# A change to a kernel

A Trainium2 kernel in raw Bass. Each change is traced through the code before it is run; then its result is given, and at the end why.

## The inputs

The reference program's inputs, by name, type and shape:

~~~text
x: float32 [64, 32, 256]
ctx_1024: float32 [64, 257, 256]
mask_Bx1xSxS2_bf0: bool [64, 1, 32, 257]
L0_xattn_q_w: float32 [256, 256]
L0_xattn_q_b: float32 [256]
L0_xattn_k_w: float32 [256, 256]
L0_xattn_k_b: float32 [256]
L0_xattn_v_w: float32 [256, 256]
L0_xattn_v_b: float32 [256]
L0_xattn_o_w: float32 [256, 256]
L0_xattn_o_b: float32 [256]
L0_attn_Wq: float32 [256, 256]
L0_attn_bq: float32 [256]
L0_attn_Wk: float32 [256, 256]
L0_attn_bk: float32 [256]
L0_attn_Wv: float32 [256, 256]
L0_attn_bv: float32 [256]
L0_attn_Wo: float32 [256, 256]
L0_attn_bo: float32 [256]
L0_ffn_weight: float8_e4m3fn [256, 256]
L0_ffn_weight_scale: float32 []
L0_ffn_bias: float32 [256]
L1_xattn_w_q: float32 [256, 256]
L1_xattn_b_q: float32 [256]
L1_xattn_w_k: float32 [256, 256]
L1_xattn_b_k: float32 [256]
L1_xattn_w_v: float32 [256, 256]
L1_xattn_b_v: float32 [256]
L1_xattn_w_o: float32 [256, 256]
L1_xattn_b_o: float32 [256]
L1_attn_gate_w1: float32 [256, 64]
L1_attn_gate_b1: float32 [64]
L1_attn_gate_w2: float32 [64, 32]
L1_attn_gate_b2: float32 [32]
L1_attn_U_w: float32 [256, 32]
L1_attn_V_w: float32 [256, 32]
L1_attn_conv_w: float32 [256, 3]
L1_attn_out_w: float32 [32, 256]
L1_attn_out_b: float32 [256]
L1_ffn_router_w: float32 [256, 8]
L1_ffn_router_b: float32 [8]
L1_ffn_sw1: float32 [256, 512]
L1_ffn_sb1: float32 [512]
L1_ffn_sw2: float32 [512, 256]
L1_ffn_sb2: float32 [256]
L1_ffn_rw1: float32 [8, 256, 512]
L1_ffn_rb1: float32 [8, 512]
L1_ffn_rw2: float32 [8, 512, 256]
L1_ffn_rb2: float32 [8, 256]
~~~

## The kernel

This version passes the check below. Parts that the changes do not touch are left out, as marked.

~~~python
from contextlib import ExitStack
import numpy as np
import concourse.bass as bass
from concourse import mybir
F32 = mybir.dt.float32
F32R = mybir.dt.float32r
BF16 = mybir.dt.bfloat16
I32 = mybir.dt.int32
U8 = mybir.dt.uint8
FP8 = mybir.dt.float8e4
ALU = mybir.AluOpType
ACT = mybir.ActivationFunctionType
AX = mybir.AxisListType
B, S, D = 64, 32, 256
SK = 257
SP = SK + SK % 2
P = 128
NT = B * S // P
BT = P // S
H, DH = 16, 16
# ... lines 21 to 27 stand in the diff
E, HID = 8, 512
HM = HID // P
TG = 4
TOP = 2
SLOTS = (TOP * B * S + E * (P - 1)) // P
# ... lines 33 to 36 left out
def build(nc, a):
    with ExitStack() as ctx:
        def sb(name, shape, dt=F32):
            return ctx.enter_context(nc.sbuf_tensor(name, shape, dt))
        def sem(name):
            return ctx.enter_context(nc.semaphore(name))
        x1_weights = ctx.enter_context(ExitStack())
        def x1_sb(name, shape, dt=F32):
            return x1_weights.enter_context(nc.sbuf_tensor(name, shape, dt, side="right"))
        class Scratch(ExitStack):
            def __call__(self, name, shape, dt=F32):
                return self.enter_context(nc.sbuf_tensor(name, shape, dt))
        psum = ctx.enter_context(nc.psum_tensor("psum", [P, 8, 512], F32))
        x = sb("x", [P, NT, D])
        ln_rstd = sb("ln_rstd", [P, NT])
        ident = sb("ident", [P, P])
# ... lines 53 to 64 left out
        def hold(eng, semaphore, count):
            if eng not in passed:
                passed[eng] = sem(f"passed_{len(passed)}")
            eng.wait_ge(semaphore, count)
            eng.sem_inc(passed[eng], 1)
        def link(dve, ins, n=1):
# ... lines 71 to 82 left out
        def pool_rstd(pool, stats, count, g):
# ... lines 84 to 88 left out
            own = slice(g * U, (g + 1) * U)
# ... lines 90 to 236 left out
        def small_scalar(act):
            nc.scalar.preload_act_table(ACT.Exp)
            act.wait_ge(sm_zeroed, 2)
            def step(n, live):
                if live(0):
# ... lines 242 to 247 left out
                    nc.scalar.activation(sm_xn[:, u, :], x[:, r, :], ACT.Identity, bias=ln_shift[:, r:r + 1],
                                         scale=ln_rstd[:, r:r + 1]).then_inc(sm["norm_ready"], 1)
# ... lines 250 to 256 left out
                if live(1):
# ... lines 258 to 261 left out
                    nc.scalar.activation(sm_v[:, u, :, 0:DH], psum[:, V, 0:D].rearrange("p (h d) -> p h d", d=DH),
                                         ACT.Copy).then_inc(sm["v_ready"], 1)
                if live(4):
# ... lines 265 to 268 left out
                    nc.scalar.activation(sm_oT[:, u, :, :].rearrange("p k s -> p (k s)"), psum[:, OUT, 0:D],
                                         ACT.Copy).then_inc(sm["oT_ready"], 1)
                if live(2):
# ... lines 272 to 281 stand in the diff
        def small_vector(dve):
            def bias(c):
                dve.wait_ge(c.bias_product, 1)
                dve.wait_ge(c.weights_loaded, 16 * 3)
# ... lines 286 to 379 left out
        def small_bias(eng, c):
# ... lines 381 to 385 left out
            low = slice(2 * S, P)
# ... lines 387 to 393 left out
        def small_pool(pool):
# ... lines 395 to 401 left out
            for t in range(len(smalls) * NT):
# ... lines 403 to 406 left out
                nc.gpsimd.tensor_tensor(x[:, r, :], x[:, r, :], c.b_o[:], ALU.add).then_inc(sm["x_biased"], 1)
                if t == 8:
                    small_bias(nc.gpsimd, smalls[1])
                if t >= 10 and t % U == 2 and (t - 10) // U < NT // U + 2:
                    g = (t - 10) // U
# ... lines 412 to 420 stand in the diff
        f8_bits = sb("f8_bits", [P, KC * D], U8)
        f8_w = sb("f8_w", [P, KC, D], BF16)
        f8 = {s: sem(f"ffn0_{s}") for s in (
            "weights_loaded", "w_ready", "norm_ready", "amax_ready", "scale_ready", "inv_ready", "scaled", "exponent_ready",
# ... lines 425 to 448 left out
        def ffn_magic(dve, i):
# ... lines 450 to 455 left out
            for u in range(U):
                dve.wait_ge(f8["exponent_ready"], U * i + u + 1)
                nc.vector.tensor_scalar(f8_magic[:, u, :], f8_magic[:, u, :], 2.0 ** -6, 1.5 * 2.0 ** 20, ALU.max,
                                        ALU.mult).then_inc(f8["magic_ready"], 1)
        def ffn_outputs(dve, i):
            dve.wait_ge(f8["total_ready"], i + 1)
            for u in range(U):
                t = U * i + u
                dve.wait_ge(f8["out_done"], U * i + 2 * (u // 2 + 1))
                dve.wait_ge(f8["x_biased"], t + 1)
                nc.vector.scalar_tensor_tensor(out=x[:, t, :], in0=fed(u), scalar=f8_total[:, i % 2, u:u + 1],
                                               in1=x[:, t, :], op0=ALU.mult, op1=ALU.add).then_inc(f8["x_updated"], 1)
# ... lines 468 to 474 stand in the diff
                if i > 0:
                    ffn_magic(dve, i)
# ... lines 477 to 479 left out
                for u in range(U):
                    dve.wait_ge(f8["added"], U * i + u + 1)
                    nc.vector.tensor_tensor(f8_q[:, u, :], f8_xn[:, i % 2, u, :], f8_magic[:, u, :], ALU.subtract).then_inc(f8["q_ready"], 1)
# ... lines 483 to 497 left out
                    nc.gpsimd.tensor_tensor(x[:, t, :], x[:, t, :], f8_bias[:], ALU.add).then_inc(f8["x_biased"], 1)
# ... lines 499 to 502 left out
        def ffn_tensor(pe, i):
# ... lines 504 to 513 left out
            for v in range(PAIRS):
# ... lines 515 to 517 left out
                for u in range(2 * v, 2 * v + 2):
                    for k in range(KC):
                        mm = nc.tensor.matmul(fed(u), f8_qT[:, u, k, :], f8_w[:, k, :], start=(k == 0), stop=(k == KC - 1),
                                              skip_group_check=True)
                mm.then_inc(f8["out_done"], 2)
        def ffn_normalise(act, i):
            group_ready(act, "ffn0", i)
            for u in range(U):
                t = U * i + u
                nc.scalar.activation(f8_xn[:, i % 2, u, :], x[:, t, :], ACT.Identity, bias=ln_shift[:, t:t + 1],
                                     scale=ln_rstd[:, t:t + 1]).then_inc(f8["norm_ready"], 1)
        def ffn_scalar(act):
            def scale(i):
                act.wait_ge(f8["inv_ready"], i + 1)
                for u in range(U):
                    v = f8_xn[:, i % 2, u, :]
# ... lines 534 to 540 stand in the diff
                for v in range(PAIRS):
                    act.wait_ge(f8["qT_done"], U * i + 2 * v + 2)
                    if i > 0:
                        act.wait_ge(f8["out_done"], U * (i - 1) + 2 * v + 2)
                    nc.scalar.activation(f8_qT[:, 2 * v:2 * v + 2, :, :].rearrange("p u k s -> p (u k s)"),
                                         psum[:, v, :].bitcast(BF16)[:, 0:2 * D], ACT.Copy).then_inc(f8["qT_ready"], 2)
# ... lines 547 to 561 left out
        x1_wv = x1_sb("x1_wv", [P, KC, D])
        x1_wo = x1_sb("x1_wo", [P, KC, D])
        x1_bq = x1_sb("x1_bq", [P, KC])
        x1_bk = x1_sb("x1_bk", [P, KC])
# ... lines 566 to 610 stand in the diff
                    pe.wait_ge(x1["xT_ready"], PAIRS * (i - 1) + v + 1)
                for n in range(2):
# ... lines 613 to 616 left out
            pe.wait_ge(x1["xT_ready"], PAIRS * (i + 1))
# ... lines 618 to 626 left out
        def queries_normalise(act, i):
# ... lines 628 to 630 left out
            for u in range(U):
                t = U * i + u
                nc.scalar.activation(x1_xn[:, u, :], x[:, t, :], ACT.Identity, bias=ln_shift[:, t:t + 1],
                                     scale=ln_rstd[:, t:t + 1]).then_inc(x1["norm_ready"], 1)
        def queries_scalar(act, i):
            if i > 0:
                act.wait_ge(x1["q_done"], KC * i)
            for v in range(PAIRS):
                act.wait_ge(x1["xT_done"], PAIRS * i + v + 1)
                nc.scalar.activation(x1_xT[:, :, v * 2 * P:(v + 1) * 2 * P].rearrange("p k (u s) -> p k u s", u=2),
                                     psum[:, 4 + v, :].rearrange("p (u k s) -> p k u s", u=2, k=KC), ACT.Copy).then_inc(x1["xT_ready"], 1)
            for m in range(KC):
                act.wait_ge(x1["q_done"], KC * i + m + 1)
                nc.scalar.activation(x1_qT[:, m, i * U * P:(i + 1) * U * P], psum[:, 6 + m, :], ACT.Identity,
                                     bias=x1_bq[:, m:m + 1]).then_inc(x1["q_ready"], 1)
        def context_high(act, t, par, k):
            act.wait_ge(x1["ctx_loaded"], 16 * (t + 1))
            nc.scalar.activation(x1_cs[par][0][:, k, :], x1_ctx[:, k, :], ACT.Copy).then_inc(x1["ctx_high"], 1)
# ... lines 649 to 673 stand in the diff
                    tile(t, t % 2, t > 0, t < NT, t < NT - 1)
                return
            tile(0, 0, False, True, True)
            with eng.Fori(0, (NT - 2) // 2) as i:
# ... lines 678 to 681 left out
        def exact(out, pairs, first, last, **kw):
            for n, (v, w) in enumerate(pairs):
                mm = nc.tensor.matmul(out, v, w, start=(first and n == 0), stop=(last and n == len(pairs) - 1), **kw)
            return mm
        def parts(v, w):
            return ((v[0], w[0]), (v[0], w[1]), (v[1], w[0]))
# ... lines 688 to 739 stand in the diff
                    pe.wait_ge(x1["max_ready"], J * t + G * b)
                for m in range(KC):
                    for rg in range(G):
                        rows = slice(32 * rg, 32 * rg + 32)
                        mm = nc.tensor.matmul(psum[2 * S * m:2 * S * (m + 1), 2 + rg, 0:SK], x1_qs[rows, par, m, b, :],
                                              x1_k[rows, b % 2, m, 0:SK], start=True, stop=True, skip_group_check=True)
# ... lines 746 to 794 stand in the diff
                    mix_turn(pe, 0)
                tile(t, *rest)
# ... lines 797 to 823 stand in the diff
                        context_high(act, t + 1, 1 - par, b)
                    if after and b == 2:
# ... lines 826 to 845 stand in the diff
                        if b == 0:
                            dve.wait_ge(x1["mask_ready"], 1 + t + 1)
                        hold(dve, x1["scores_done"], BT * t + b + 1)
                        for rg in range(G):
                            n = column(b, rg)
                            if before or b > 0:
                                hold(dve, x1["exp_ready"], J * t + G * (b - 1) + rg + 1)
# ... lines 853 to 895 stand in the diff
                nc.gpsimd.tensor_tensor(low[:], w[:], high[:].bitcast(F32), ALU.subtract).then_inc(x1["w_split"], 1)
        def x1_context(eng, t, par):
            high, low = x1_cs[par]
            eng.wait_ge(x1["ctx_high"], KC * (t + 1))
            eng.tensor_tensor(low[:], x1_ctx[:], high[:].bitcast(F32), ALU.subtract).then_inc(x1["ctx_split"], 1)
        def x1_queries(pool, t, par):
            if isinstance(t, int) and t == 0:
                pool.wait_ge(tables_loaded, 16 * 3)
                pool.wait_ge(x1["q_ready"], KC)
            for half in range(2):
                for m in range(KC):
                    ins = nc.gpsimd.tensor_tensor(x1_qs[:, par, m, :, half * S:(half + 1) * S],
# ... lines 908 to 928 stand in the diff
                    x1_context(pool, t + 1, 1 - par)
                    x1_queries(pool, t + 1, 1 - par)
# ... lines 931 to 938 stand in the diff
            x1_tiles(pool, tile)
        on_u, on_v = slice(GH, GH + R), slice(GH + R, GH + 2 * R)
# ... lines 941 to 954 left out
        def mix_vector(dve):
# ... lines 956 to 959 left out
            def convolve(i):
                dve.wait_ge(mx["xT_ready"], U * (i + 1))
                for n, (j, to, source) in enumerate(((0, slice(1, S), slice(0, S - 1)), (2, slice(0, S - 1), slice(1, S)))):
                    for k in range(KC):
                        if n > 0:
                            dve.wait_ge(mx["conv_part"], KC * i + k + 1)
                        rows = lambda v: v[i % 2][:, k, :].rearrange("p (b s) -> p b s", s=S)
# ... lines 967 to 1080 left out
                    nc.gpsimd.tensor_tensor(x[:, t, :], x[:, t, :], me_b2[:], ALU.add).then_inc(me["x_biased"], 1)
# ... lines 1082 to 1099 left out
        me_rows = nc.dram_tensor("moe1_rows", (NT * P, D), F32).ap()
# ... lines 1101 to 1446 left out
        def moe_sync(sp):
# ... lines 1448 to 1458 left out
            rows = me_rows.rearrange("(t p) c -> p t c", p=P)
# ... lines 1460 to 1476 left out
        with Scratch() as scratch:
# ... lines 1478 to 1507 left out
            sm_rinv = scratch("sm_rinv", [P, U, H])
            sm_pT = scratch("sm_pT", [P, U, H * S])
# ... lines 1510 to 1516 stand in the diff
            x1_qT = scratch("x1_qT", [P, KC, NT * P])
# ... lines 1518 to 1533 stand in the diff
            mx_gate = scratch("mx_gate", [GH + R, U * P])
            mx_sum = scratch("mx_sum", [GH + R, U * P])
# ... lines 1536 to 1604 left out
        def _(sp):
# ... lines 1606 to 1627 left out
            sp.dma_start(f8_bits[:], a["ffn0_w"]).then_inc(f8["weights_loaded"], 16)
            sp.dma_start(f8_ws[:], a["ffn0_ws"]).then_inc(f8["weights_loaded"], 16)
            sp.dma_start(f8_bias[:], a["ffn0_bias"]).then_inc(f8["weights_loaded"], 16)
            c = small["xattn0"]
            for t in range(U, NT):
# ... lines 1633 to 1639 stand in the diff
                sp.dma_start(dst, a[f"mix1_{src}"]).then_inc(mx["weights_loaded"], 16)
            for dst, src in ((me_ws, "ws"), (me_b1, "b1"), (me_b2, "b2"), (me_rw, "rw"), (me_rb, "rb")):
                sp.dma_start(dst[:], a[f"moe1_{src}"]).then_inc(me["weights_loaded"], 16)
            sp.dma_start(x1_ctx[:], a["ctx"][0]).then_inc(x1["ctx_loaded"], 16)
            sp.dma_start(x1_mask8[:], a["mask"][0]).then_inc(x1["mask_loaded"], 16)
            with sp.Fori(1, NT) as t:
                hold(sp, x1["ctx_split"], t)
                sp.dma_start(x1_ctx[:], a["ctx"][t]).then_inc(x1["ctx_loaded"], 16)
# ... lines 1648 to 1650 left out
        @block.tensor
        def _(pe):
# ... lines 1653 to 1659 stand in the diff
                    queries_tensor(pe, i - 1)
            x1_first_pieces(pe)
# ... lines 1662 to 1668 left out
        def _(act):
# ... lines 1670 to 1689 left out
            slot_scalar(act)
# ... lines 1691 to 1696 stand in the diff
                    nc.vector.bn_stats(bn_out[:, t, :], x[:, t, :]).then_inc(x_stats, 1)
# ... lines 1698 to 1713 left out
        def _(pool):
# ... lines 1715 to 1725 left out
def layout(inputs):
    f = {k: np.asarray(v) for k, v in inputs.items()}
    out = {}
    rows = lambda w: np.ascontiguousarray(w.reshape(KC, P, -1).transpose(1, 0, 2))
    wide = lambda v: np.ascontiguousarray(np.broadcast_to(v.reshape(1, -1), (P, v.size)))
    half = np.array([h * DH + d for h in range(H) for d in list(range(0, DH, 2)) + list(range(1, DH, 2))])
# ... lines 1732 to 1741 stand in the diff
    out["mask"] = np.ascontiguousarray(np.broadcast_to(masks, (NT, L, S, BT, SK))).reshape(NT, P, BT * SK)
    for name, q, k, v, o, perm in (
            ("xattn0", "L0_xattn_q", "L0_xattn_k", "L0_xattn_v", "L0_xattn_o", slice(None)),
# ... lines 1745 to 1753 left out
        out[f"{name}_b_qk"] = wide(np.concatenate([b[0][perm], b[1][perm]]))
        out[f"{name}_b_v"] = np.ascontiguousarray(np.broadcast_to(b[2].reshape(KC, P).T[:, :, None], (P, KC, P)))
        out[f"{name}_b_o"] = wide(b[3])
# ... lines 1757 to 1767 stand in the diff
    out["xattn1_bk"] = np.ascontiguousarray(f["L1_xattn_b_k"].reshape(KC, P).T)
    out["xattn1_bv"] = np.ascontiguousarray(np.broadcast_to(f["L1_xattn_b_v"][by_pair].T[:, :, None], (P, KC, P)))
# ... lines 1770 to 1798 left out
    out["bias_rows"] = (p[:, None] % S + (p[:, None] >= 3 * S) == 0).astype(np.float32)
    freqs = 1.0 / 10000.0 ** (np.arange(DH // 2) / (DH // 2))
    ang = (p % S)[:, None] * freqs[None]
# ... lines 1802 to 1809 stand in the diff
def kernel(**inputs):
# ... lines 1811 to 1821 left out
~~~

## The check

Each version is built for the chip and then run in the instruction-level simulator with its race detector on. The run must end, and the outputs must be finite and agree with the reference within bounds. A version can fail by a data race, a semaphore race, a deadlock, NaN or inf, wrong values, a read of memory that it has not written, or a refusal by the build. The simulator fills memory that was never written with NaN and refuses most reads of bytes that still belong to an earlier tile. The race detector takes semaphore waits and drains, with what follows from them, as order. Queue order serves between TensorE's matmuls and transposes, except in the row-tile case below; on another engine it does not order a compute instruction's write after an earlier compute instruction's read, whatever the distance. It also counts as data races, when nothing orders them, two engines on one PSUM bank and 32-partition quadrant, reads included; two matmuls from different row tiles of one tiling mode into one bank and quadrant; and two Pool instructions in which different Q7 cores both read or both write the same 16 partitions, the cores being counted from each operand's start partition. A wait on an engine's compute instruction covers its earlier compute instructions. Most reads of SBUF or PSUM bytes last written under another tensor's name are refused, padding included.

## Change 1, to the kernel above

~~~diff
--- before.py
+++ after.py
@@ -21,7 +21,6 @@
 G = H // BT
 DO = DH + 1
 L = BT
-LAST = 32
 KC = D // P
 U = 4
 R, GH = 32, 64
@@ -272,10 +271,6 @@
                     t, u = n(2)
                     act.wait_ge(sm["shifted"], t + 1)
                     nc.scalar.activation(sm_p[:, u, :], sm_p[:, u, :], ACT.Exp, scale=DH ** -0.5).then_inc(sm["exp_ready"], 1)
-                if n(0)[0] == 20:
-                    act.wait_ge(x1["weights_loaded"], 16 * 9)
-                    nc.scalar.activation(x1_cls[0][:].rearrange("p k c -> p (k c)"), x1_cl[:].rearrange("p k c -> p (k c)"),
-                                         ACT.Copy).then_inc(x1["last_high"], 1)
                 if n(0)[0] == len(smalls) * NT + 1:
                     ffn_normalise(act, 0)
             steps(4, step)
@@ -412,9 +407,6 @@
                     pool_rstd(pool, sm["stats_ready"], U * (g + 1), g % (NT // U))
                 if t == 20:
                     x1_pool_weights(pool)
-                if t == 23:
-                    pool.wait_ge(x1["last_high"], 1)
-                    nc.gpsimd.tensor_tensor(x1_cls[1][:], x1_cl[:], x1_cls[0][:].bitcast(F32), ALU.subtract).then_inc(x1["last_split"], 1)
         PAIRS = U // 2
         f8_bias = sb("f8_bias", [P, D])
         f8_ws = sb("f8_ws", [P, 1])
@@ -468,7 +460,7 @@
             for u in range(U):
                 row_stats(dve, U * i + u, f8["x_updated"], U * i + u + 1, f8["stats_ready"])
         def ffn_vector(dve):
-            dve.wait_ge(x1["weights_loaded"], 16 * 9)
+            dve.wait_ge(x1["weights_loaded"], 16 * 8)
             dve.wait_ge(x1["bias_product"], 1)
             nc.vector.tensor_tensor(x1_bo[:], psum[:, 6, 0:D], x1_bo[:], ALU.add).then_inc(x1["bias_ready"], 1)
             for i in range(ROUNDS):
@@ -534,7 +526,6 @@
                     nc.scalar.activation(v, v, ACT.Identity, scale=f8_inv[:, u:u + 1]).then_inc(f8["scaled"], 1)
             scale(0)
             ffn_normalise(act, 1)
-            x1_last_scalar(act)
             for i in range(ROUNDS):
                 if i + 1 < ROUNDS:
                     scale(i + 1)
@@ -566,45 +557,24 @@
         x1_bv = x1_sb("x1_bv", [P, KC, P])
         x1_bo = x1_sb("x1_bo", [P, D])
         x1_ctx = x1_sb("x1_ctx", [P, KC, BT * SP])
-        x1_cl = x1_sb("x1_cl", [P, KC, NT * LAST])
-        x1_cls = [x1_sb(f"x1_cl{n}", [P, KC, NT * LAST], F32R) for n in ("h", "l")]
-        x1_vl = x1_sb("x1_vl", [P, NT // U, D])
         x1_mask8 = x1_sb("x1_mask8", [P, BT * SK], U8)
         x1_wks = [x1_sb(f"x1_wk{n}", [P, KC, D], F32R) for n in ("h", "l")]
         x1_wvs = [x1_sb(f"x1_wv{n}", [P, KC, D], F32R) for n in ("h", "l")]
-        row_pick = x1_sb("row_pick", [P, D])
+        row_pick = x1_sb("row_pick", [P, 2])
         half_scale = x1_sb("half_scale", [P, 2])
         x1 = {s: sem(f"xattn1_{s}") for s in (
             "weights_loaded", "bias_product", "bias_ready", "norm_ready", "xT_done", "xT_ready", "q_done", "q_ready",
             "w_split", "ctx_loaded", "ctx_high", "ctx_split", "mask_loaded", "mask_ready",
-            "q_spread", "k0_done", "k1_done", "k0_free", "k1_free", "vT_done", "vT_free", "scores_done",
-            "max_ready", "exp_ready", "pT_ready", "pv_done", "last_done", "vlbd_ready", "rinv_ready", "last_high", "last_split", "vl_done", "vl_ready",
-            "heads_ready", "oT_ready", "x_biased", "stats_ready")}
+            "q_spread", "kv0_done", "kv1_done", "kv0_free", "kv1_free", "scores_done",
+            "max_ready", "exp_ready", "void_ready", "pT_ready", "pv_done", "ones_ready", "rinv_ready", "scaled", "heads_ready", "o_ready", "oT_ready", "x_biased", "stats_ready")}
         J = BT * G
         def x1_bias_product(pe):
-            pe.wait_ge(x1["weights_loaded"], 16 * 9)
+            pe.wait_ge(x1["weights_loaded"], 16 * 8)
             pe.wait_ge(sm["o_ready"], len(smalls) * NT)
             for k in range(KC):
                 mm = nc.tensor.matmul(psum[:, 6, 0:D], x1_bv[:, k, :], x1_wo[:, k, :], start=(k == 0), stop=(k == KC - 1))
             mm.then_inc(x1["bias_product"], 1)
-        def vl_bank(g):
-            return psum[:, 4 + g // 2, g % 2 * D:(g % 2 + 1) * D]
-        def x1_last_values(pe):
-            pe.wait_ge(x1["last_split"], 1)
-            pe.wait_ge(x1["w_split"], 4)
-            for g in range(NT // U):
-                for k in range(KC):
-                    mm = exact(vl_bank(g), parts([c[:, k, g * P:(g + 1) * P] for c in x1_cls], [w[:, k, :] for w in x1_wvs]),
-                               k == 0, k == KC - 1)
-                mm.then_inc(x1["vl_done"], 1)
-        def x1_last_scalar(act):
-            for v in range(PAIRS):
-                act.wait_ge(x1["vl_done"], 2 * (v + 1))
-                nc.scalar.activation(x1_vl[:, 2 * v:2 * v + 2, :].rearrange("p g c -> p (g c)"), psum[:, 4 + v, :],
-                                     ACT.Copy).then_inc(x1["vl_ready"], 2)
         def queries_tensor(pe, i):
-            if i == 0:
-                pe.wait_ge(x1["vl_ready"], NT // U)
             for v in range(PAIRS):
                 pe.wait_ge(x1["norm_ready"], U * i + 2 * v + 2)
                 if i > 0:
@@ -649,25 +619,28 @@
         def mask(act, t, par):
             act.wait_ge(x1["mask_loaded"], 16 * (t + 1))
             nc.scalar.activation(x1_mask[par][:].rearrange("p b s -> p (b s)"), x1_mask8[:], ACT.Copy, scale=-MASKED).then_inc(x1["mask_ready"], 1)
-        PIECES = [("plT", 0, -1), ("k0", 1, 0), ("k1", 1, 0), ("k0", 2, 0), ("k1", 2, 0), ("out", 0, -1),
-                  ("k0", 3, 0), ("k1", 3, 0), ("k0", 0, 1), ("k1", 0, 1)]
-        LEAD = 8
+        PIECES = [("k0", 1, 0), ("k1", 1, 0), ("v0", 1, 0), ("v1", 1, 0),
+                  ("k0", 2, 0), ("k1", 2, 0), ("v0", 2, 0), ("v1", 2, 0), ("o0", 0, -1), ("o1", 0, -1),
+                  ("k0", 3, 0), ("k1", 3, 0), ("v0", 3, 0), ("v1", 3, 0),
+                  ("k0", 0, 1), ("k1", 0, 1), ("v0", 0, 1), ("v1", 0, 1)]
+        LEAD = 14
         CB = BT // 2
-        KB = SK // S
+        KB = SK // S + 1
+        VO = 2 * DH + 1
         def column(b, rg):
             return (rg // CB) * 2 * BT + b * CB + rg % CB
-        def k_bank(n):
+        def kv_bank(n):
             return psum[:, n % 2, :]
         def place(kind, b=0):
             return next(n for n, (k, bb, _) in enumerate(PIECES) if (k, bb) == (kind, b))
-        def k_count(n, t):
+        def kv_count(n, t):
             return len(PIECES) // 2 * (t + 1) + n // 2 - (LEAD // 2 - 1)
-        def k_free(eng, n, t):
-            eng.wait_ge(x1[f"k{n % 2}_free"], k_count(n, t))
-        def k_done(eng, n, t):
-            eng.wait_ge(x1[f"k{n % 2}_done"], k_count(n, t))
-        def k_taken(eng, n, t):
-            eng.wait_ge(x1[f"k{n % 2}_free"], k_count(n, t) + 1)
+        def kv_free(eng, n, t):
+            eng.wait_ge(x1[f"kv{n % 2}_free"], kv_count(n, t))
+        def kv_done(eng, n, t):
+            eng.wait_ge(x1[f"kv{n % 2}_done"], kv_count(n, t))
+        def kv_taken(eng, n, t):
+            eng.wait_ge(x1[f"kv{n % 2}_free"], kv_count(n, t) + 1)
         def x1_tiles(eng, tile):
             if eng in (nc.tensor, nc.gpsimd):
                 for t in range(NT + 1):
@@ -688,52 +661,38 @@
         def x1_first_pieces(pe):
             pe.wait_ge(x1["w_split"], 4)
             for k in range(2):
-                pe.sem_inc(x1[f"k{k}_free"], 1)
-            for n in range(LEAD, len(PIECES)):
+                pe.sem_inc(x1[f"kv{k}_free"], 1)
+            for n in (LEAD, LEAD + 1):
                 x1_piece(pe, n, -1, 1, True)
         def x1_piece(pe, n, t, par, there):
             kind, b, whose = PIECES[n]
-            k_free(pe, n, t)
+            kv_free(pe, n, t)
             if not there:
-                pe.sem_inc(x1[f"k{n % 2}_done"], 1)
-                pe.sem_inc(x1[f"k{n % 2}_free"], 1)
+                pe.sem_inc(x1[f"kv{n % 2}_done"], 1)
+                pe.sem_inc(x1[f"kv{n % 2}_free"], 1)
                 return
-            out = k_bank(n)
-            if kind in ("k0", "k1"):
+            out = kv_bank(n)
+            m = slice(int(kind[1]) * P, int(kind[1]) * P + P)
+            if kind == "k0" and b == 0:
+                pe.wait_ge(x1["ctx_split"], t + 1 + 1)
+            if kind[0] in "kv":
                 ct = x1_cs[(par + 1) % 2 if whose == 1 else par]
-                if kind == "k0" and b == 0:
-                    pe.wait_ge(x1["ctx_split"], t + 1 + 1)
-                m = slice(int(kind[1]) * P, int(kind[1]) * P + P)
                 for k in range(KC):
-                    mm = exact(out[:, 0:SP], parts([w[:, k, m] for w in x1_wks], [c[:, k, b * SP:(b + 1) * SP] for c in ct]),
-                               k == 0, k == KC - 1)
-            elif kind == "plT":
-                pe.wait_ge(x1["exp_ready"], J * t)
-                low = LAST * ((t - 1) % U)
-                mm = nc.tensor.matmul(out[low:low + J, 0:P], x1_p[:, :, SK - 1], ident[:], start=True, stop=True, skip_group_check=True)
-            elif kind == "out":
+                    mm = exact(out[:, 0:SP], parts([w[:, k, m] for w in (x1_wks if kind[0] == "k" else x1_wvs)],
+                                                   [c[:, k, b * SP:(b + 1) * SP] for c in ct]), k == 0, k == KC - 1)
+            else:
                 pe.wait_ge(x1["oT_ready"], t)
                 for k in range(KC):
-                    mm = nc.tensor.matmul(out[:, 0:D], x1_oT[:, k * P:(k + 1) * P], x1_wo[:, k, :],
+                    mm = nc.tensor.matmul(out[:, 0:P], x1_oT[:, k * P:(k + 1) * P], x1_wo[:, k, m],
                                           start=(k == 0), stop=(k == KC - 1))
-            mm.then_inc(x1[f"k{n % 2}_done"], 1)
-        def x1_values_turned(pe, n, ct):
-            b = n % BT
-            if n > 0:
-                pe.wait_ge(x1["vT_free"], n)
-            for m in range(KC):
-                for k in range(KC):
-                    mm = exact(psum[:, 6, m * D:(m + 1) * D], parts([w[:, k, m * P:(m + 1) * P] for w in x1_wvs],
-                                                                   [c[:, k, b * SP:b * SP + D] for c in ct]),
-                               k == 0, k == KC - 1, skip_group_check=True)
-            mm.then_inc(x1["vT_done"], 1)
+            mm.then_inc(x1[f"kv{n % 2}_done"], 1)
         def x1_tensor(pe):
             pe.wait_ge(f8["x_updated"], NT)
             def piece(n, t, par, there):
                 x1_piece(pe, n, t, par, there)
             def scores(t, par, b):
                 for m in range(KC):
-                    k_taken(pe, place(f"k{m}", b), t - (b == 0))
+                    kv_taken(pe, place(f"k{m}", b), t - (b == 0))
                 if b == 0:
                     pe.wait_ge(x1["q_spread"], t + 1)
                 if not (isinstance(t, int) and t + b == 0):
@@ -746,49 +705,38 @@
                 mm.then_inc(x1["scores_done"], 1)
             def values(t, b):
                 i = BT * t + b
-                pe.wait_ge(x1["pT_ready"], 2 * (i + 1))
-                pe.wait_ge(x1["vT_free"], i + 1)
+                for m in range(KC):
+                    kv_taken(pe, place(f"v{m}", b), t - (b == 0))
+                if i == 0:
+                    pe.wait_ge(x1["ones_ready"], 2)
                 if b == 0 and t > 0:
-                    pe.wait_ge(x1["heads_ready"], t)
-                for rg in range(G):
-                    n = column(b, rg)
-                    c, r = rg // CB, rg % CB
+                    pe.wait_ge(x1["heads_ready"], 2 * t)
+                for c in range(2):
+                    pe.wait_ge(x1["pT_ready"], 2 * i + c + 1)
                     for kb in range(KB):
                         for j in range(L):
-                            own = slice(S * j, S * (j + 1))
-                            mm = nc.tensor.matmul(psum[own, 7, n * DH:(n + 1) * DH], x1_pT[own, b % 2, c, r, kb, :],
-                                                  x1_v[own, b % 2, c, kb, r * DH:(r + 1) * DH],
-                                                  start=(b == 0 and rg == 0 and kb == 0), stop=False, skip_group_check=True)
+                            rows = slice(S * j, S * j + (S if kb < KB - 1 else 2))
+                            e = c * BT + b
+                            mm = nc.tensor.matmul(psum[2 * S * (j % 2):2 * S * (j % 2 + 1), 6 + j // 2, e * VO:(e + 1) * VO],
+                                                  x1_pT[rows, b % 2, c, kb, :], x1_v[rows, b % 2, c, kb, :],
+                                                  start=(b + c + kb == 0), stop=False, skip_group_check=True)
                 mm.then_inc(x1["pv_done"], 1)
-            def last_key(t):
-                k_taken(pe, place("plT"), t)
-                pe.wait_ge(x1["pv_done"], BT * t)
-                pe.wait_ge(x1["vlbd_ready"], (t - 1) // U + 1)
-                rows = slice(LAST * ((t - 1) % U), LAST * ((t - 1) % U + 1))
-                for j in range(L):
-                    mm = nc.tensor.matmul(psum[S * j:S * (j + 1), 7, 0:D], x1_plT[rows, j * S:(j + 1) * S], x1_vlbd[rows, (t - 1) // U, j, :],
-                                          start=False, stop=True, skip_group_check=True)
-                mm.then_inc(x1["last_done"], 1)
             def tile(t, par, before, own, after):
                 for b in range(BT):
                     here = own if b < BT - 1 else after
-                    if b == 0:
-                        piece(place("plT"), t, par, before)
                     if own:
                         scores(t, par, b)
+                    for n in (place("k0", (b + 1) % BT), place("k1", (b + 1) % BT)):
+                        piece(n, t, par, here)
                     if b > 0 and own or b == 0 and before:
                         values(t - (b == 0), (b - 1) % BT)
-                    k = place("k0", (b + 1) % BT)
-                    piece(k, t, par, here)
-                    if b == 0 and before:
-                        last_key(t)
-                    piece(k + 1, t, par, here)
-                    if here:
-                        x1_values_turned(pe, BT * t + b + 1, x1_cs[par if b < BT - 1 else 1 - par])
+                    for n in (place("v0", (b + 1) % BT), place("v1", (b + 1) % BT)):
+                        piece(n, t, par, here)
                     if b == 1:
-                        piece(place("out"), t, par, before)
-            pe.wait_ge(x1["q_ready"], KC * NT // U)
-            x1_values_turned(pe, 0, x1_cs[0])
+                        piece(place("o0"), t, par, before)
+                        piece(place("o1"), t, par, before)
+            for n in (LEAD + 2, LEAD + 3):
+                piece(n, -1, 1, True)
             def tile_or_turn(t, *rest):
                 if t == NT:
                     pe.wait_ge(x1["max_ready"], J * NT)
@@ -797,27 +745,24 @@
             x1_tiles(pe, tile_or_turn)
         def x1_scalar(act):
             nc.scalar.preload_act_table(ACT.Exp)
-            def take_keys(b, t):
-                for m in range(KC):
-                    n = place(f"k{m}", b)
-                    k_done(act, n, t)
-                    nc.scalar.activation(x1_k[:, b % 2, m, :], k_bank(n)[:, 0:SP], ACT.Identity,
-                                         bias=x1_bk[:, m:m + 1]).then_inc(x1[f"k{n % 2}_free"], 1)
-            take_keys(0, -1)
+            def take_keys(b, t, m):
+                n = place(f"k{m}", b)
+                kv_done(act, n, t)
+                nc.scalar.activation(x1_k[:, b % 2, m, :], kv_bank(n)[:, 0:SP], ACT.Identity,
+                                     bias=x1_bk[:, m:m + 1]).then_inc(x1[f"kv{n % 2}_free"], 1)
+            for m in range(KC):
+                take_keys(0, -1, m)
             def tile(t, par, before, own, after):
                 for b in range(BT):
-                    if b == 0 and before:
-                        n = place("plT")
-                        k_done(act, n, t)
-                        nc.scalar.activation(x1_plT[:], k_bank(n)[:, 0:P], ACT.Copy).then_inc(x1[f"k{n % 2}_free"], 1)
-                    if own:
-                        for rg in range(G):
-                            n = column(b, rg)
-                            act.wait_ge(x1["max_ready"], J * t + G * b + rg + 1)
-                            nc.scalar.activation(x1_p[:, n, :], x1_s[:, rg, :], ACT.Exp, bias=x1_nmax[:, par, n:n + 1], scale=-1.0,
-                                                 accum_out=x1_sum[:, par, n:n + 1]).then_inc(x1["exp_ready"], 1)
-                    if own if b < BT - 1 else after:
-                        take_keys((b + 1) % BT, t)
+                    for m in range(KC):
+                        if own:
+                            for rg in range(CB * m, CB * (m + 1)):
+                                n = column(b, rg)
+                                act.wait_ge(x1["max_ready"], J * t + G * b + rg + 1)
+                                nc.scalar.activation(x1_p[:, n, 0:SK], x1_s[:, rg, :], ACT.Exp, bias=x1_nmax[:, par, n:n + 1],
+                                                     scale=-1.0).then_inc(x1["exp_ready"], 1)
+                        if own if b < BT - 1 else after:
+                            take_keys((b + 1) % BT, t, m)
                     if not after and own and b == 2:
                         mix_normalise(act, 0)
                     if after and b in (0, 1):
@@ -826,20 +771,25 @@
                         mask(act, t + 1, 1 - par)
             x1_tiles(act, tile)
         def x1_vector(dve):
-            def take_values(t, b):
-                i = BT * t + b
-                dve.wait_ge(x1["vT_done"], i + 1)
+            def take_values(b, t, i):
                 if not (isinstance(i, int) and i < 2):
                     dve.wait_ge(x1["pv_done"], i - 1)
-                nc.vector.transpose(x1_v[:, b % 2].rearrange("p c k r -> p (c k r)"), psum[:, 6, :]).then_inc(x1["vT_free"], 1)
+                for m in range(KC):
+                    n = place(f"v{m}", b)
+                    kv_done(dve, n, t)
+                    nc.vector.transpose(x1_v[:, b % 2, m, :, 0:2 * DH], kv_bank(n)[:, 0:KB * S]).then_inc(x1[f"kv{n % 2}_free"], 1)
             def turn(t, b, c):
                 i = BT * t + b
                 n = column(b, CB * c)
                 hold(dve, x1["exp_ready"], J * t + G * b + CB * (c + 1))
+                if c == 0:
+                    dve.wait_ge(x1["void_ready"], i + 1)
                 if not (isinstance(i, int) and i < 2):
                     dve.wait_ge(x1["pv_done"], i - 1)
-                nc.vector.transpose(x1_pT[:, b % 2, c].rearrange("p r k s -> p r (k s)"), x1_p[:, n:n + CB, 0:KB * S]).then_inc(x1["pT_ready"], 1)
-            take_values(0, 0)
+                nc.vector.transpose(x1_pT[:, b % 2, c].rearrange("p k (r q) -> p r k q", r=CB),
+                                    x1_p[:, n:n + CB, :].rearrange("p r (k s) -> p r k s", s=S)).then_inc(x1["pT_ready"], 1)
+            nc.vector.memset(x1_v[:, :, :, :, 2 * DH:VO].rearrange("p b c k o -> p (b c k o)"), 1.0).then_inc(x1["ones_ready"], 1)
+            take_values(0, -1, 0)
             def tile(t, par, before, own, after):
                 for b in range(BT):
                     if own:
@@ -853,43 +803,50 @@
                             nc.vector.tensor_tensor_reduce(out=x1_s[:, rg, :], in0=psum[:, 2 + rg, 0:SK], in1=x1_mask[par][:, b, :], scale=1.0,
                                                            scalar=-2 * MASKED, op0=ALU.add, op1=ALU.min,
                                                            accum_out=x1_nmax[:, par, n:n + 1]).then_inc(x1["max_ready"], 1)
-                    if b == 0 and before:
-                        dve.wait_ge(x1["exp_ready"], J * t)
-                        nmax, rinv = x1_nmax[:, 1 - par, :], x1_rinv[:]
-                        nc.vector.tensor_scalar(x1_void[:], nmax, 1e10, 0.0, ALU.mult, ALU.mult)
-                        nc.vector.reciprocal(rinv, x1_sum[:, 1 - par, :]).then_inc(x1["rinv_ready"], 1)
-                        dve.wait_ge(x1["rinv_ready"], 2 * t - 1)
-                        nc.vector.tensor_tensor(rinv, rinv, x1_void[:], ALU.add).then_inc(x1["rinv_ready"], 1)
+                        dve.wait_ge(x1["max_ready"], J * t + G * (b + 1))
+                        own_columns = lambda v: v.rearrange("p (c b r) -> p c b r", c=2, b=BT)[:, :, b, :]
+                        nc.vector.tensor_scalar(own_columns(x1_p[:, :, SK]), own_columns(x1_nmax[:, par, :]), 1e10, 0.0, ALU.mult,
+                                                ALU.mult).then_inc(x1["void_ready"], 1)
+                    if b == 1 and before:
+                        dve.wait_ge(x1["o_ready"], t)
+                        nc.vector.transpose(x1_oT[:], x1_o[:]).then_inc(x1["oT_ready"], 1)
                     if own:
                         turn(t, b, 0)
                     if b == 0 and before:
+                        dve.wait_ge(x1["pv_done"], BT * t)
+                        both = psum[:, 6:8, 0:2 * BT * VO].rearrange("p j (n e) -> p j n e", e=VO)
+                        nc.vector.reciprocal(x1_rinv[:].rearrange("p (j n) -> p j n", j=2), both[:, :, :, 2 * DH]).then_inc(x1["rinv_ready"], 1)
+                        dve.wait_ge(x1["rinv_ready"], 2 * t - 1)
+                        nc.vector.tensor_tensor(x1_pick[:], x1_rinv[:].unsqueeze(2).broadcast_to([P, 2 * 2 * BT, 2]),
+                                                row_pick[:].unsqueeze(1).broadcast_to([P, 2 * 2 * BT, 2]), ALU.mult).then_inc(x1["rinv_ready"], 1)
                         dve.wait_ge(x1["rinv_ready"], 2 * t)
-                        dve.wait_ge(x1["last_done"], t)
-                        nc.vector.tensor_tensor(x1_o[:].rearrange("p (n d) -> p n d", d=DH),
-                                                psum[:, 7, 0:D].rearrange("p (n d) -> p n d", d=DH),
-                                                x1_rinv[:].unsqueeze(2).broadcast_to([P, J, DH]), ALU.mult).then_inc(x1["heads_ready"], 1)
-                    if b == 1 and before:
-                        n = place("out")
-                        k_done(dve, n, t)
-                        hold(dve, x1["x_biased"], t)
-                        row = x[:, bass.ds(t - 1, 1), :].rearrange("p o c -> p (o c)")
-                        nc.vector.tensor_tensor(row, k_bank(n)[:, 0:D], row, ALU.add).then_inc(x1[f"k{n % 2}_free"], 1)
+                        if not (isinstance(t, int) and t == 1):
+                            dve.wait_ge(x1["o_ready"], t - 1)
+                        for j in range(2):
+                            own_pick = x1_pick[:, 2 * BT * j:2 * BT * (j + 1), :].unsqueeze(3).broadcast_to([P, 2 * BT, 2, DH])
+                            nc.vector.tensor_tensor(x1_o2[:, :, :, j * DH:(j + 1) * DH], both[:, j, :, 0:2 * DH].rearrange("p n (r d) -> p n r d", r=2),
+                                                    own_pick, ALU.mult).then_inc(x1["heads_ready"], 1)
                     if own:
                         turn(t, b, 1)
                     if own if b < BT - 1 else after:
-                        take_values(t, b + 1)
-                    if b == 0 and before:
-                        dve.wait_ge(x1["heads_ready"], t)
-                        nc.vector.transpose(x1_oT[:], x1_o[:]).then_inc(x1["oT_ready"], 1)
+                        take_values((b + 1) % BT, t, BT * t + b + 1)
+                    if b == 1 and before:
+                        hold(dve, x1["x_biased"], t)
+                        for m in range(KC):
+                            n = place(f"o{m}")
+                            kv_done(dve, n, t)
+                            row = x[:, bass.ds(t - 1, 1), m * P:(m + 1) * P].rearrange("p o c -> p (o c)")
+                            nc.vector.tensor_tensor(row, kv_bank(n)[:, 0:P], row, ALU.add).then_inc(x1[f"kv{n % 2}_free"], 1)
                     if b == BT - 1 and before:
-                        n = place("out")
-                        hold(dve, x1[f"k{n % 2}_free"], k_count(n, t) + 1)
+                        for m in range(KC):
+                            n = place(f"o{m}")
+                            hold(dve, x1[f"kv{n % 2}_free"], kv_count(n, t) + 1)
                         nc.vector.bn_stats(bn_out[:, bass.ds(t - 1, 1), :].rearrange("p o c -> p (o c)"),
                                            x[:, bass.ds(t - 1, 1), :].rearrange("p o c -> p (o c)")).then_inc(x1["stats_ready"], 1)
             x1_tiles(dve, tile)
             dve.wait_ge(x1["stats_ready"], NT)
         def x1_pool_weights(pool):
-            pool.wait_ge(x1["weights_loaded"], 16 * 9)
+            pool.wait_ge(x1["weights_loaded"], 16 * 8)
             for w, (high, low) in ((x1_wk, x1_wks), (x1_wv, x1_wvs)):
                 nc.gpsimd.tensor_copy(high[:], w[:]).then_inc(x1["w_split"], 1)
                 pool.wait_ge(x1["w_split"], 1 if w is x1_wk else 3)
@@ -908,21 +865,19 @@
                                                   x1_qT[:, m, bass.ds(t * P, P)].rearrange("p (b s) -> p b s", s=S),
                                                   half_scale[:, half:half + 1].unsqueeze(2).broadcast_to([P, BT, S]), ALU.mult)
             ins.then_inc(x1["q_spread"], 1)
-        def last_rows(pool):
-            pool.wait_ge(x1["vl_ready"], NT // U)
-            shape = [P, 2, BT, 2 * DH]
-            for g in range(NT // U):
-                for j in range(L):
-                    ins = nc.gpsimd.tensor_tensor(
-                        x1_vlbd[:, g, j, :].rearrange("p (c b r) -> p c b r", c=2, b=BT),
-                        x1_vl[:, g, :].rearrange("p (c j r) -> p c j r", c=2, j=L)[:, :, j, :].unsqueeze(2).broadcast_to(shape),
-                        row_pick[:].rearrange("p (c b r) -> p c b r", c=2, b=BT), ALU.mult)
-                ins.then_inc(x1["vlbd_ready"], 1)
+        def x1_heads(pool, t):
+            pool.wait_ge(x1["heads_ready"], 2 * t)
+            if not (isinstance(t, int) and t == 1):
+                pool.wait_ge(x1["oT_ready"], t - 1)
+            nc.gpsimd.tensor_tensor(x1_o[:].rearrange("p (n c) -> p n c", c=2 * DH), x1_o2[:, :, 0, :], x1_o2[:, :, 1, :],
+                                    ALU.add).then_inc(x1["o_ready"], 1)
         def x1_pool(pool):
             pool.wait_ge(x1["bias_ready"], 1)
             pool.wait_ge(x1["norm_ready"], NT)
             pool.wait_ge(x1["q_ready"], KC * NT // U)
             def tile(t, par, before, own, after):
+                if before:
+                    x1_heads(pool, t)
                 if after:
                     if before:
                         pool.wait_ge(x1["scores_done"], BT * t + 1)
@@ -931,8 +886,6 @@
                 if own:
                     row = x[:, bass.ds(t, 1), :].rearrange("p o c -> p (o c)")
                     nc.gpsimd.tensor_tensor(row, row, x1_bo[:], ALU.add).then_inc(x1["x_biased"], 1)
-                    if not before:
-                        last_rows(pool)
                     if t > U and t % U == 2:
                         g = t // U - 1
                         pool_rstd(pool, x1["stats_ready"], U * (g + 1), g)
@@ -1510,7 +1463,7 @@
             sm_o = scratch("sm_o", [P, U, D])
             sm_oT = scratch("sm_oT", [P, U, KC, P])
         with Scratch() as scratch:
-            x1_p = scratch("x1_p", [P, J, SK])
+            x1_p = scratch("x1_p", [P, J, KB * S])
             x1_k = scratch("x1_k", [P, 2, KC, SP])
             x1_s = scratch("x1_s", [P, G, SK])
             x1_xT = scratch("x1_xT", [P, KC, U * P])
@@ -1518,16 +1471,14 @@
             x1_mask = [scratch(f"x1_mask{n}", [P, BT, SK], BF16) for n in range(2)]
             x1_cs = [[scratch(f"x1_ctx{par}{n}", [P, KC, BT * SP], F32R) for n in ("h", "l")] for par in range(2)]
             x1_qs = scratch("x1_qs", [P, 2, KC, BT, 2 * S])
-            x1_v = scratch("x1_v", [P, 2, 2, KB, 2 * DH])
-            x1_vlbd = scratch("x1_vlbd", [P, NT // U, L, D])
+            x1_v = scratch("x1_v", [P, 2, 2, KB, VO])
             x1_nmax = scratch("x1_nmax", [P, 2, J])
-            x1_sum = scratch("x1_sum", [P, 2, J])
             x1_rinv = scratch("x1_rinv", [P, J])
-            x1_void = scratch("x1_void", [P, J])
-            x1_plT = scratch("x1_plT", [P, P])
+            x1_pick = scratch("x1_pick", [P, 2 * 2 * BT, 2])
+            x1_o2 = scratch("x1_o2", [P, 2 * BT, 2, 2 * DH])
+            x1_pT = scratch("x1_pT", [P, 2, 2, KB, 2 * S])
             x1_o = scratch("x1_o", [P, D])
             x1_oT = scratch("x1_oT", [P, D])
-            x1_pT = scratch("x1_pT", [P, 2, 2, 2, KB, S])
         with Scratch() as scratch:
             mx_xT, mx_y = ([scratch(f"mx_{v}{n}", [P, KC, U * P]) for n in range(2)] for v in ("xT", "y"))
             mx_h = scratch("mx_h", [GH, U * P])
@@ -1633,7 +1584,7 @@
                 sp.wait_ge(sm["v_done"], t - U + 1)
                 sp.dma_start(sm_cT[:, t % U], a["ctx32"][t]).then_inc(c.ctx_loaded[t % U], 16)
             for dst, src in ((x1_wq, "wq"), (x1_wk, "wk"), (x1_wv, "wv"), (x1_wo, "wo"), (x1_bq, "bq"), (x1_bk, "bk"),
-                             (x1_bv, "bv"), (x1_bo, "bo"), (x1_cl, "cl")):
+                             (x1_bv, "bv"), (x1_bo, "bo")):
                 sp.dma_start(dst[:], a[f"xattn1_{src}"]).then_inc(x1["weights_loaded"], 16)
             for dst, src in ((mx_w[:], "w"), (mx_b1[:], "b1"), (mx_w2[:], "w2"), (mx_b2[on_u, :], "b2"), (mx_conv[:], "conv"),
                              (mx_wo[:], "wo"), (mx_keep[on_v, :], "keep")):
@@ -1653,7 +1604,6 @@
             pe.wait_ge(consts_loaded, 16 * 5)
             small_tensor(pe)
             x1_bias_product(pe)
-            x1_last_values(pe)
             for i in range(ROUNDS):
                 ffn_tensor(pe, i)
                 if i > 0:
@@ -1691,6 +1641,7 @@
             shared_scalar(act, range(NG // 2, NG))
         @block.vector
         def _(dve):
+            nc.vector.memset(psum[:, 0:2, D:KB * S], 0.0).then_inc(x1["ones_ready"], 1)
             for i in range(NT // U):
                 dve.wait_ge(x_loaded[i], 16)
                 for t in range(U * i, U * (i + 1)):
@@ -1732,10 +1683,7 @@
     out["x"] = f["x"].reshape(B * S, D)
     ctx = f["ctx_1024"].reshape(NT, BT, SK, KC, P).transpose(0, 4, 3, 1, 2)
     pairs = np.concatenate([ctx, ctx[..., 2 * SK - SP:SK]], axis=-1)
-    order = [b for _ in range(2) for b in range(BT) for _ in range(2)]
-    last = ctx[..., SK - 1][..., order * (LAST // len(order))]
     out["ctx"] = pairs.reshape(NT, P, KC, BT * SP)
-    out["xattn1_cl"] = last.transpose(1, 2, 0, 3).reshape(P, KC, NT * LAST)
     out["ctx32"] = np.ascontiguousarray(
         ctx[..., :S].reshape(NT, P, KC, BT * S))
     masks = f["mask_Bx1xSxS2_bf0"].reshape(NT, 1, BT, S, SK).transpose(0, 1, 3, 2, 4)
@@ -1757,11 +1705,12 @@
     out["ffn0_w"] = rows(f["L0_ffn_weight"].view(np.uint8).T).reshape(P, KC * D)
     out["ffn0_ws"] = np.ascontiguousarray(np.broadcast_to(f["L0_ffn_weight_scale"].reshape(1, 1), (P, 1)))
     out["ffn0_bias"] = wide(f["L0_ffn_bias"])
-    by_lane = np.array([P * m + 32 * rg + DH * half + d for m in range(2) for half in range(2) for rg in range(G) for d in range(DH)])
-    by_pair = by_lane.reshape(4, 2, 2 * DH).transpose(1, 0, 2).reshape(KC, P)
+    lane = lambda m, half, c, r: [P * m + 32 * (2 * c + r) + DH * half + d for d in range(DH)]
+    two = range(2)
+    by_block = np.array([lane(m, half, c, r) for c in two for m in two for half in two for r in two]).reshape(-1)
+    by_pair = np.array([lane(m, half, c, r) for c in two for half in two for r in two for m in two]).reshape(KC, P)
     for n in "qk":
         out[f"xattn1_w{n}"] = rows(f[f"L1_xattn_w_{n}"].T)
-    by_block = by_lane.reshape(4, 2, 2 * DH).transpose(1, 0, 2).reshape(-1)
     out["xattn1_wv"] = rows(f["L1_xattn_w_v"].T[:, by_block])
     out["xattn1_wo"] = np.ascontiguousarray(f["L1_xattn_w_o"].T[by_pair].transpose(1, 0, 2))
     out["xattn1_bq"] = np.ascontiguousarray(f["L1_xattn_b_q"].reshape(KC, P).T)
@@ -1802,8 +1751,7 @@
     out["rope_cos"] = np.concatenate([np.cos(ang), np.cos(ang)], 1).astype(np.float32)
     out["rope_sin"] = np.concatenate([-np.sin(ang), np.sin(ang)], 1).astype(np.float32)
     out["causal"] = np.where(np.arange(S)[None] > (p % S)[:, None], CAUSAL, 0.0).astype(np.float32)
-    one = np.repeat(np.eye(BT * G, dtype=np.float32), DH, axis=1)
-    out["row_pick"] = np.concatenate([one, np.zeros((LAST - BT * G, D), np.float32)] * U)
+    out["row_pick"] = (p[:, None] // S % 2 == np.arange(2)[None]).astype(np.float32)
     out["half_scale"] = (((p[:, None] // DH) % 2 == np.arange(2)[None]) * -DH ** -0.5).astype(np.float32)
     out["mix1_keep"] = np.ascontiguousarray(np.broadcast_to((np.arange(U * P) % S != 0).astype(np.float32), (R, U * P)))
     return {k: np.ascontiguousarray(v) for k, v in out.items()}
~~~

### Trace

1. The hunks in order.
 - `LAST` goes.
 - `small_scalar` and `small_pool` lose the `last_high`/`last_split` pair.
 - `weights_loaded` waits go from 16*9 to 16*8.
 - `x1_cl`, `x1_cls`, `x1_vl`, `x1_last_values` and `x1_last_scalar` go; `row_pick` becomes [P, 2].
 - The `k0/k1` semaphores become `kv0/kv1`; `PIECES` has 18 entries, `LEAD` is 14, `KB` is 9, `VO` is 33.
 - Values become pieces in banks 0/1. PV goes to banks 6 and 7 with a ones column. Key 256 and a void column form block 8.
 - ACT, DVE and Pool loops follow; `x1_heads` is new.
 - `x1_p` becomes [P, 16, 288], `x1_pT` [P, 2, 2, 9, 64], `x1_v` [P, 2, 2, 9, 33]; `x1_pick` and `x1_o2` are new.
 - DVE starts with a memset of `psum[:, 0:2, 256:288]`.
 - The host layout drops `cl` and reorders the projection weights.

2. Constants: NT = 16, BT = 4, G = 4, CB = 2, J = 16, KC = 2, SP = 258, KB = 257//32 + 1 = 9, KB*S = 288. The DMA list now has eight weights, so 16*8 = 128 is exactly reached. Both printed waits agree.

3. Does the piece count start right? `kv_count(n,t)` = 9(t+1) + n//2 - 6. For n = 14, t = -1 it is 1, met by the `sem_inc` in `x1_first_pieces`. For n = 16 it is 2, met by `take_keys(0, -1, m)`. For n = 0, t = 0 it is 3, met by `take_values(0, -1, 0)`. A middle trip, n = 0 at t = 5, needs 48; at t = 4, n = 16 needs 47 and its release makes 48. Each tile advances nine per bank. At t = 0 the absent `o0/o1` pieces raise both done and free, so the count holds.

4. Do the engines circle? In tile t, b = 0, PE runs scores, `k0/k1` of b = 1, then `values(t-1, 3)`, then `v0/v1`. DVE's `turn(t,0,0)` needs two exps, which follow scores. Its wait `pv_done >= 4t` needs `values(t-1,3)`, whose `pT_ready` came from the preceding DVE tile. The `k1` piece reuses bank 1, freed by the preceding `take_values`. `v0` needs ACT's `take_keys(1, t, 0)`, which follows exps 0 and 1 only. Pool's `x1_heads(t)` needs `heads_ready` 2t, and DVE waits for `o_ready` only at b = 1. No cycle appears.

5. The last tile: t = 16 has own false, before true. PE runs `values(15,3)` at b = 0 and `o0/o1` at b = 1; absent pieces only raise counts. DVE takes heads, turns `x1_oT`, adds both halves, then waits for both releases before `bn_stats`. It closes.

6. PV geometry: for j = 0..3 the output goes to partitions 64*(j%2), bank 6 + j//2. Row tiles 0 and 1 share bank 6 but use different quadrants; 0 and 2 use different banks. The Trainium skill's PSUM page requires unordered row tiles of one tiling mode to be kept apart by bank or quadrant, and this gives it. `start` is set only at b + c + kb = 0, once per j on its own bank and quadrant pair; later columns find clear bits and overwrite. Width is 8*33 = 264, below 512. Row ones: `VO - 1` = 32 is the ones column and `both[:, :, :, 32]` the sum.

7. The removed `q_ready` wait in `x1_tensor`: banks 6 and 7 held query projections. The first `values` follows `scores`, which waits for `q_spread`; Pool raises that after `pool.wait_ge(x1["q_ready"], KC * NT // U)`. Ordered.

8. Head layout: score partitions are (m, half, s), so j = 2m + half. `by_block` is (c, m, half, r, d); piece v{c} turned in 32-blocks puts (r, d) on partition block j. The output partition is (half, r, q), and `row_pick` chooses r by p//32 % 2. Summing over r gives (c, b, m, d); the turn gives rows (half, r, m, d) for each c, as in `by_pair`. Consistent.

9. Space: `x1_p` grows 16*31*4 = 1984 bytes, `x1_pT` 1024, `x1_v` 656, `x1_pick` and `x1_o2` add 2176. `x1_vlbd` alone returns 4*4*256*4 = 16384. No pressure.

10. Who writes the new V tail? `nc.vector.transpose(x1_v[...], kv_bank(n)[:, 0:KB * S])` reads columns 0..287. `exact(out[:, 0:SP], ...)` writes 0..257. Columns 258..287 get the new opening DVE memset, which covers 256..287 of banks 0 and 1. The users of these banks up to these transposes write no further than column 257, so its zeros stay there under the same name `psum`. So V's tail is written. PE's first early use of these banks against that memset lies in omitted lines; its order cannot be judged.

11. Does P have the same cover? `x1_p` is now [P, J, KB * S], 288 columns. The writers are:
 - ACT: `nc.scalar.activation(x1_p[:, n, 0:SK], ...)`, columns 0..256.
 - DVE: `own_columns(x1_p[:, :, SK])`, column 257.
Columns 258..287 have no printed writer. The old tensor was [P, J, 257], so they did not exist before the change, and no added line fills them. The two `ones_ready` increments belong to the PSUM memset and the `x1_v` ones memset.

12. Are those columns read? In `turn(0, 0, 0)`, n = `column(0, 0)` = 0, and the transpose input is `x1_p[:, n:n + CB, :].rearrange("p r (k s) -> p r k s", s=S)`, that is x1_p[:, 0:2, 0:288]. Block k = 8 holds columns 256..287, of which 30 per head were never written as `x1_p`. PE later takes only two rows of that block, `S if kb < KB - 1 else 2`, so the garbage would not reach a sum. The transpose itself still reads those bytes. `x1_p` lies in a Scratch space following the `sm_` tensors, so the bytes are either unwritten or last written under another name; both are refused.

13. Could the wait structure or the void write avoid it? `void_ready` orders only column 257, on the same engine. Every turn in every tile reads all 288 columns, so the first one already meets it on any schedule.

14. Remaining places: `void_ready` rises 4 per tile and `turn` waits i + 1. The `x1_o2` rewrite waits for `o_ready`, and `x1_o` for `oT_ready`. The reciprocal, pick and heads chain waits at 2t - 1 and 2t. The first V transpose pairs [P, 9, 32] with [P, 288]; whether the builder minds the differing dimensions the Trainium skill does not say.

15. Ranking: the certain fault is the first `turn` transpose reading `x1_p` columns 258..287, which nothing shown writes under that name. Possible but unproved are the opening memset's order against PE and the builder's view of the transpose shapes. The forecast is a refusal of an uninitialised or stale read.

Verdict before the run: it reads memory that it has not written, or goes out of bounds (chance of passing: 7 in 100).

### Result

The version read memory that it had not written, or went out of bounds.

~~~text
RuntimeError: Attempt to read data for sbuf tensor x1_p (id: 93) accessed memory that's potentially conflicting with
  - f8_xn (line 47, 
~~~

## Trying a fix

Steps 11 and 12 found it: `x1_p` (id 93) is the tensor `turn` reads, columns 258 to 287 the unwritten ones; `f8_xn` (line 47) is an earlier owner of its bytes. The message is cut there. Spreading the void over 257..287 fills them before `void_ready`.

~~~diff
--- before.py
+++ after.py
@@ -806,6 +806,7 @@
                         dve.wait_ge(x1["max_ready"], J * t + G * (b + 1))
                         own_columns = lambda v: v.rearrange("p (c b r) -> p c b r", c=2, b=BT)[:, :, b, :]
-                        nc.vector.tensor_scalar(own_columns(x1_p[:, :, SK]), own_columns(x1_nmax[:, par, :]), 1e10, 0.0, ALU.mult,
-                                                ALU.mult).then_inc(x1["void_ready"], 1)
+                        tail = x1_p[:, :, SK:KB * S].rearrange("p (c b r) s -> p c b r s", c=2, b=BT)[:, :, b, :, :]
+                        void = own_columns(x1_nmax[:, par, :]).unsqueeze(3).broadcast_to([P, 2, CB, KB * S - SK])
+                        nc.vector.tensor_scalar(tail, void, 1e10, 0.0, ALU.mult, ALU.mult).then_inc(x1["void_ready"], 1)
                     if b == 1 and before:
                         dve.wait_ge(x1["o_ready"], t)
~~~

Each `b` now writes all 31 tail columns of its four heads before either turn reads them. Exps write 0 to 256, so nothing overlaps, and counts and space stay. PE takes only two rows of block 8, so the copies reach no sum. The write has three free dimensions with a broadcast input, a form the printed code uses on `tensor_tensor`. A race hidden so far, such as the early `x1_v` ones memset over older scratch, is the main doubt. Chance of passing: 66 in 100.

The patched version passed the check.

The run confirms the patch: the tail is written before both turns, with unchanged counts and waits; no chip ran it. It ends the refused read, but it only quiets the check: block 8's extra rows never reached a sum, so the outputs are the same without it. It adds no order, but rewrites the tail every tile. In the forecast, "its four heads" is false: each `b` has four entries, together sixteen heads. The feared `x1_v` race did not appear.

## Why change 1 failed

The check's rule decides the case: most reads of bytes last written under another tensor's name are refused, padding included, and this transpose's read is one of them. Before the change, KB was 8, so `turn` read only `x1_p[:, n:n + CB, 0:KB * S]`, columns 0 to 255, all of which the exps wrote.

Only the checker objects. The transpose works on independent 32×32 blocks (the Trainium skill's Vector engine page), and `values` takes two rows of block 8 per matmul: `S if kb < KB - 1 else 2`.

The trace in hindsight. The forecast of a refusal was right, and steps 11 and 12 decided it. Three steps hold slips that do not touch the verdict. Step 2 says that both printed waits agree, where three are printed with 16 * 8, on DVE, PE and Pool. Step 4 says that DVE waits for `o_ready` only at b = 1, but from t = 2 on it also waits at b = 0, for t - 1. The same step's `pv_done >= 4t` is the wait of the heads block at b = 0; `turn(t, 0, 0)` itself waits only for 4t - 1. Step 7's reason fails for tile 0: `x1_pool` makes no `x1_queries` call for tile 0, so that call likely stands in left-out lines, and its only printed wait on the query projections is `pool.wait_ge(x1["q_ready"], KC)`; `q_spread` alone does not order the first `values` after all query projections. Step 10 left the opening PSUM memset against PE open, and step 14 the transpose shapes; the patched version has both unchanged and passed, so the check accepts them.

To carry over. When a tensor is padded so that a block operation can take whole blocks, add up the columns that its writers cover under that tensor's name and compare them with the operation's full read, even where the padded results are never used.
